# A change to a kernel

A Trainium2 kernel in Tile for eight cores. Each change is traced through the code before it is run; then its result is given, and at the end why.

## The inputs

From the reference program:

~~~python
kernel_name = 'mk_sandwich_d1_jaxref_r4_ddaa05'
_drawn_inputs = setup_float32
def setup_float32(seed: int=0):
    np.random.seed(seed)
    _w = jnp.asarray
    def _L0_attn_setup():
        import jax, jax.numpy as jnp
        import numpy as np
        import math
        D_MODEL = 512
        N_HEADS = 16
        D_HEAD = 128
        BATCH = 2
        SEQ = 512
        key = jax.random.key(0)
        ks = jax.random.split(key, 5)
        std = 0.02
        x = jax.random.normal(ks[0], (BATCH, SEQ, D_MODEL), dtype=jnp.float32)
        W_Q = std * jax.random.normal(ks[1], (N_HEADS, D_HEAD, D_MODEL), dtype=jnp.float32)
        W_K = std * jax.random.normal(ks[2], (N_HEADS, D_HEAD, D_MODEL), dtype=jnp.float32)
        W_V = std * jax.random.normal(ks[3], (N_HEADS, D_HEAD, D_MODEL), dtype=jnp.float32)
        W_O = std * jax.random.normal(ks[4], (N_HEADS, D_MODEL, D_HEAD), dtype=jnp.float32)
        return {'x': x, 'W_Q': W_Q, 'W_K': W_K, 'W_V': W_V, 'W_O': W_O}
    _L0_attn_in = _L0_attn_setup()
    def _L0_ffn_setup():
        import jax, jax.numpy as jnp
        import numpy as np
        D_MODEL = 512
        HIDDEN = int(2 * D_MODEL * 4 / 3)
        def ternary_quant(w):
            s = jnp.mean(jnp.abs(w))
            q = jnp.clip(jnp.round(w / s), -1.0, 1.0) * s
            return w + jax.lax.stop_gradient(q - w)
        key = jax.random.key(0)
        k0, k1, k2, k3 = jax.random.split(key, 4)
        x = jax.random.normal(k0, (4, 1024, D_MODEL), dtype=jnp.float32)
        std_in = 1.0 / np.sqrt(D_MODEL)
        std_h = 1.0 / np.sqrt(HIDDEN)
        w1 = jax.random.uniform(k1, (HIDDEN, D_MODEL), jnp.float32, -std_in, std_in)
        w3 = jax.random.uniform(k2, (HIDDEN, D_MODEL), jnp.float32, -std_in, std_in)
        w2 = jax.random.uniform(k3, (D_MODEL, HIDDEN), jnp.float32, -std_h, std_h)
        return {'x': x, 'w1': w1, 'w3': w3, 'w2': w2}
    _L0_ffn_in = _L0_ffn_setup()
    _d = {'L0_attn_x': _L0_attn_in['x'], 'L0_attn_W_Q': _L0_attn_in['W_Q'], 'L0_attn_W_K': _L0_attn_in['W_K'], 'L0_attn_W_V': _L0_attn_in['W_V'], 'L0_attn_W_O': _L0_attn_in['W_O'], 'L0_ffn_w1': _L0_ffn_in['w1'], 'L0_ffn_w3': _L0_ffn_in['w3'], 'L0_ffn_w2': _L0_ffn_in['w2']}
    _x0 = _d['L0_attn_x']
    _d['L0_attn_x'] = jax.random.normal(jax.random.fold_in(jax.random.key(0), 1), (2, 1024, 512), dtype=_x0.dtype)
    del _x0
    return _d
def setup_float32(seed=0):
    import zlib
    import numpy as np
    out = dict(_drawn_inputs(seed))
    spreads = {}
    factors = {}
    for name, (base, spread) in spreads.items():
        noise = np.random.default_rng([zlib.crc32(name.encode()), seed]).standard_normal(out[name].shape)
        drawn = base * np.exp(spread * noise) if base else spread * noise
        out[name] = jnp.asarray(drawn.astype(out[name].dtype))
    for name, factor in factors.items():
        out[name] = (out[name] * factor).astype(out[name].dtype)
    return out
def setup_inputs():
    return {k: jnp.asarray(v).astype(jnp.bfloat16) for k, v in setup_float32(0).items()}
~~~

## The kernel

This version passes the check below.

~~~python
import functools
import math
import ml_dtypes
import numpy as np
from concourse import bass, mybir
F32 = mybir.dt.float32
BF16 = mybir.dt.bfloat16
ALU = mybir.AluOpType
ACTF = mybir.ActivationFunctionType
AX = mybir.AxisListType
D = 512
S = 1024
HID = 1365
HPC = 4
GROUPS = [list(range(8))]
EPS = 1e-5
NCH = 11
RANGE_LO = 1e-20
RANGE_HI = 1e20
CHUNKS = ((0, 512), (512, 256), (768, 256))
def input_shard_spec():
    heads = (("core_b", "hbm"), None, None)
    return {
        "L0_attn_W_Q": heads,
        "L0_attn_W_K": heads,
        "L0_attn_W_V": heads,
        "L0_attn_W_O": heads,
    }
def kernel(tc, ins, outs):
    nc = tc.nc
    out = outs[0]
    x_rows = ins["L0_attn_x"][:, :, :].flatten_outer_dims()
    wq, wk, wv, wo = (ins["L0_attn_W_" + n] for n in "QKVO")
    w1, w3, w2 = ins["L0_ffn_w1"], ins["L0_ffn_w3"], ins["L0_ffn_w2"]
    scale = 1.0 / math.sqrt(128)
    cst = np.zeros((128, 288), np.float32)
    cst[:, 0:128] = np.eye(128)
    for p in range(128):
        cst[p, 128 + (p // 64) * 16 + p % 16] = 1.0
    cst[:, 160:288] = np.triu(np.ones((128, 128)))
    ctable = nc.inline_tensor(cst.astype(ml_dtypes.bfloat16))
    mtab = np.ones((8, 48), np.float32)
    mtab[7, : 1360 - 1317] = 0.0
    mtable = nc.inline_tensor(mtab)
    with (
        tc.tile_pool(name="const", bufs=1) as cp,
        tc.tile_pool(name="work", bufs=2) as wp,
        tc.tile_pool(name="work3", bufs=3) as wp3,
        tc.tile_pool(name="natp", bufs=3) as npl,
        tc.tile_pool(name="xnp", bufs=4) as xp,
        tc.tile_pool(name="small", bufs=8) as sp,
        tc.tile_pool(name="ps_s", bufs=2, space=bass.MemoryType.PSUM) as ps_s,
        tc.tile_pool(name="ps_f", bufs=1, space=bass.MemoryType.PSUM) as ps_f,
        tc.tile_pool(name="ps_z", bufs=2, space=bass.MemoryType.PSUM) as ps_z,
        tc.tile_pool(name="ps_m", bufs=3, space=bass.MemoryType.PSUM) as ps_m,
    ):
        cc_t = cp.tile([128, 288], BF16, name="cc_t")
        nc.sync.dma_start(out=cc_t[:], in_=ctable[:, :])
        ident = cc_t[:, 0:128]
        sel = cc_t[:, 128:160]
        tri = cc_t[:, 160:288]
        nat = {}
        def load_w(n, w, eng):
            tl = npl.tile([128, HPC, D], BF16, name="nat")
            eng.dma_start(out=tl[:], in_=w[:, :, :].rearrange("h e d -> e h d"))
            nat[n] = tl
        with tc.manual_schedule(engines={mybir.EngineType.SP, mybir.EngineType.Activation}):
            load_w("q", wq, nc.sync)
            pid = nc.partition_id(engines=[mybir.EngineType.SP, mybir.EngineType.Activation])
            base = nc.snap((pid // 4) * 1024)
            xt2 = [cp.tile([128, 2, D], BF16, name=f"x{t2}") for t2 in range(4)]
            def load_x(t2, eng):
                eng.dma_start(out=xt2[t2][:],
                              in_=x_rows[bass.ds(base + t2 * 256, 256), :].rearrange("(t p) d -> p t d", p=128))
            load_x(0, nc.scalar)
            load_x(1, nc.scalar)
            load_w("k", wk, nc.scalar)
            load_x(2, nc.sync)
            load_x(3, nc.sync)
            load_w("v", wv, nc.sync)
            offA = nc.snap(pid * 176)
            offB = nc.s_assert_within(nc.snap(pid * 176 + 128 - (pid // 7) * 43), 0, HID - 48)
            nA = cp.tile([128, 2, D], BF16, name="nA")
            nB = cp.tile([48, 2, D], BF16, name="nB")
            for m, w in ((0, w1), (1, w3)):
                nc.sync.dma_start(out=nA[:, m], in_=w[bass.ds(offA, 128), :])
                nc.sync.dma_start(out=nB[:, m], in_=w[bass.ds(offB, 48), :])
            n2 = cp.tile([128, 4, 176], BF16, name="n2")
            with nc.allow_non_contiguous_dma("w2 column slices"):
                nc.sync.dma_start(out=n2[:, :, 0:128], in_=w2[:, bass.ds(offA, 128)].rearrange("(k p) r -> p k r", p=128))
                nc.sync.dma_start(out=n2[:, :, 128:176], in_=w2[:, bass.ds(offB, 48)].rearrange("(k p) r -> p k r", p=128))
                maskp = cp.tile([48, 1], F32, name="maskp")
                nc.sync.dma_start(out=maskp[:], in_=mtable[bass.ds(pid, 1), :].rearrange("o p -> p o"))
                maskf = cp.tile([128, 48], F32, name="maskf")
                nc.sync.dma_start(out=maskf[:], in_=mtable[bass.ds(pid, 1), :].to_broadcast([128, 48]))
            wonat = npl.tile([128, HPC, D], BF16, name="nat")
            for h in range(HPC):
                nc.sync.dma_start(out=wonat[:, h].rearrange("p (k e) -> p k e", k=4),
                                  in_=wo[h, :, :].rearrange("(k p) e -> p k e", p=128))
            xo = []
            for c, (s0, w) in enumerate(CHUNKS):
                J = w // 128
                t_ = cp.tile([32 * J, D], BF16, name=f"xo{c}")
                for j in range(J):
                    for b in range(2):
                        q = j * 32 + b * 16
                        nc.sync.dma_start(out=t_[q:q + 16, :],
                                          in_=x_rows[bass.ds(pid * 16 + (b * 1024 + s0 + j * 128), 16), :])
                xo.append(t_)
        ones32 = cp.tile([128, 128], F32, name="ones32")
        nc.vector.memset(ones32[:], 1.0)
        mhalf = cp.tile([128, 1], F32, name="mhalf")
        nc.vector.memset(mhalf[:], -0.5)
        eps_t = cp.tile([128, 1], F32, name="eps_t")
        nc.vector.memset(eps_t[:], EPS)
        def copy(i, o, a):
            if i % 2 == 0:
                nc.vector.tensor_copy(out=o, in_=a)
            else:
                nc.scalar.copy(out=o, in_=a)
        def stats(src, n=128):
            st = sp.tile([n, 6], F32, name="st")
            nc.vector.bn_stats(out=st[:], in_=src)
            mv = sp.tile([n, 2], F32, name="mv")
            nc.vector.bn_aggr(out=mv[:], in_=st[:])
            return mv
        def rsqrt(out, var, eps, n):
            p = var.shape[0]
            nc.gpsimd.tensor_scalar(out=out, in0=var, scalar1=eps, scalar2=None, op0=ALU.add)
            nc.gpsimd.tensor_tensor(out=out, in0=out, in1=mhalf[0:p, 0:1].to_broadcast([p, n]), op=ALU.pow)
        def ln_stats(src, eps, n):
            mv = stats(src, n)
            rstd = sp.tile([n, 1], F32, name="rstd")
            rsqrt(rstd[:], mv[:, 1:2], eps, 1)
            return mv, rstd
        def ln_add(dst, src, res, eps, tmp, n, on_act=False):
            mv, rstd = ln_stats(src, eps, n)
            if on_act:
                yield
                nmr = sp.tile([n, 1], F32, name="nmr")
                nc.vector.scalar_tensor_tensor(out=nmr[:], in0=mv[:, 0:1], scalar=-1.0, in1=rstd[:], op0=ALU.mult,
                                               op1=ALU.mult)
                nc.scalar.activation(out=tmp, in_=src, func=ACTF.Identity, scale=rstd[:], bias=nmr[:])
                yield
                nc.vector.tensor_tensor(out=dst, in0=tmp, in1=res, op=ALU.add)
            else:
                nc.vector.tensor_scalar(out=tmp, in0=src, scalar1=mv[:, 0:1], scalar2=None, op0=ALU.subtract)
                yield
                nc.vector.scalar_tensor_tensor(out=dst, in0=tmp, scalar=rstd[:], in1=res, op0=ALU.mult, op1=ALU.add)
        xnT = cp.tile([128, 4, S], BF16, name="xnT")
        wT = {n: cp.tile([128, 4, D], BF16, name=f"w{n}T") for n in "qkv"}
        nc.vector.memset(wT["v"][:, 0, :], 0.0)
        def weight_T(n, who):
            for k in range(4):
                pt = ps_m.tile([128, 4, 128], BF16, name="pm")
                for h in range(HPC):
                    nc.tensor.transpose(pt[:, h], nat[n][:, h, k * 128:(k + 1) * 128], ident)
                copy(who, wT[n][:, k, :], pt[:].rearrange("p h e -> p (h e)"))
        def x_stats(t):
            mv = sp.tile([128, 2], F32, name="mvx")
            st = sp.tile([128, 6], F32, name="st")
            nc.vector.bn_stats(out=st[:], in_=xt2[t // 2][:, t % 2])
            nc.vector.bn_aggr(out=mv[:], in_=st[:])
            rstd = sp.tile([128, 1], F32, name="rstdx")
            rsqrt(rstd[:], mv[:, 1:2], EPS, 1)
            return t, mv, rstd
        def x_norm(t, mv, rstd):
            xn = xp.tile([128, D], BF16, name="xn")
            nc.vector.tensor_scalar(out=xn[:], in0=xt2[t // 2][:, t % 2], scalar1=mv[:, 0:1], scalar2=rstd[:],
                                    op0=ALU.subtract, op1=ALU.mult)
            return t, xn
        def x_T(t, xn):
            pt = ps_m.tile([128, 4, 128], BF16, name="pm")
            for k in range(4):
                nc.tensor.transpose(pt[:, k], xn[:, k * 128:(k + 1) * 128], ident)
            copy(1, xnT[:, :, t * 128:(t + 1) * 128], pt[:])
        def warm(n):
            p = ps_f.tile([128, 512], F32, name="pf")
            for i in range(n):
                nc.tensor.matmul(p[:], lhsT=wT["v"][:, 0, 0:128], rhs=wT["v"][:, 0, :], start=True, stop=True)
        qT = cp.tile([128, HPC, S], BF16, name="qT")
        kT = cp.tile([128, HPC, S], BF16, name="kT")
        v_sb = cp.tile([128, 8, HPC, 129], BF16, name="v_sb")
        nc.gpsimd.memset(v_sb[:, :, :, 128:129], 1.0)
        def project(n, s0, w, h, who):
            dst = qT if n == "q" else kT
            G = 512 // w
            p = ps_m.tile([128, G, w], F32, name="pm")
            for g in range(G):
                for k in range(4):
                    nc.tensor.matmul(p[:, g], lhsT=wT[n][:, k, (h + g) * 128:(h + g + 1) * 128],
                                     rhs=xnT[:, k, s0:s0 + w], start=(k == 0), stop=(k == 3))
            copy(who, dst[:, h:h + G, s0:s0 + w], p[:])
        def project_v(t, who):
            p = ps_m.tile([128, 4, 128], F32, name="pm")
            for k in range(4):
                nc.tensor.matmul(p[:].rearrange("p h e -> p (h e)"), lhsT=xnT[:, k, t * 128:(t + 1) * 128],
                                 rhs=wT["v"][:, k, :], start=(k == 0), stop=(k == 3))
            copy(who, v_sb[:, t, :, 0:128], p[:])
        woT = cp.tile([128, HPC, D], BF16, name="woT")
        def out_weight_T(heads):
            for h in heads:
                pt = ps_m.tile([128, 4, 128], BF16, name="pm")
                for k in range(4):
                    nc.tensor.transpose(pt[:, k], wonat[:, h, k * 128:(k + 1) * 128], ident)
                copy(0, woT[:, h, :], pt[:].rearrange("p k d -> p (k d)"))
        zT = cp.tile([128, HPC, S], BF16, name="zT")
        rl_all = cp.tile([128, 8, HPC], F32, name="rl_all")
        def attend(c):
            s0, w = CHUNKS[c]
            J = w // 128
            mb = s0 // 128
            nm = mb + J
            segs, banks, off = {}, [], 0
            order = list(range(mb)) + [mb + j for j in range(J)]
            if J == 4:
                order = list(range(mb)) + [mb, mb + 1, mb + 3, mb + 2]
            cur, used = [], 0
            for m in order:
                st = max(0, (m - mb) * 128)
                width = w - st
                if used + width > 512:
                    banks.append((cur, off, used))
                    off, cur, used = off + used, [], 0
                cur.append((m, st, used, width))
                segs[m] = (off + used, st)
                used += width
            banks.append((cur, off, used))
            total = off + used
            zn = cp.tile([128, J, HPC, 128], BF16, name=f"zn{J}")
            pTs, zs = {}, {}
            def score(h, b):
                if b == 0:
                    pTs[h] = wp.tile([128, total], BF16, name="pT")
                pT = pTs[h]
                cur, off, used = banks[b]
                sc = ps_s.tile([128, 512], F32, name="sc")
                for m, st, o, width in cur:
                    nc.tensor.matmul(sc[:, o:o + width], lhsT=kT[:, h, m * 128:(m + 1) * 128],
                                     rhs=qT[:, h, s0 + st:s0 + w], start=True, stop=True)
                nc.scalar.activation(out=pT[:, off:off + used], in_=sc[:, 0:used], func=ACTF.Exp, scale=scale)
                for m, st, o, width in cur:
                    if m >= mb:
                        d = pT[:, off + o:off + o + 128]
                        nc.vector.tensor_tensor(out=d, in0=d, in1=tri, op=ALU.mult)
            def mix(h, j):
                pT, jp, jj = pTs[h], j // 2, j % 2
                if jj == 0:
                    zs[h, jp] = ps_z.tile([128, 512], F32, name="z")
                z = zs[h, jp][:, 0:258].rearrange("p (j e) -> p j e", j=2)
                last = mb + j
                for m in range(last + 1):
                    o, st = segs[m]
                    o += j * 128 - st
                    nc.tensor.matmul(z[:, jj], lhsT=pT[:, o:o + 128], rhs=v_sb[:, m, h, :],
                                     start=(m == 0), stop=(m == last))
                if jj == 1:
                    rl = rl_all[:, mb + jp * 2:mb + jp * 2 + 2, h]
                    nc.vector.reciprocal(out=rl, in_=z[:, :, 128])
                    nc.vector.tensor_tensor(out=zn[:, jp * 2:jp * 2 + 2, h], in0=z[:, :, 0:128],
                                            in1=rl.unsqueeze(2).to_broadcast([128, 2, 128]), op=ALU.mult)
            def flip(j):
                pt = ps_m.tile([128, 4, 128], BF16, name="pm")
                for h in range(HPC):
                    nc.tensor.transpose(pt[:, h], zn[:, j, h], ident)
                copy(j, zT[:, :, s0 + j * 128:s0 + (j + 1) * 128], pt[:])
            steps = [functools.partial(score, 0, b) for b in range(len(banks))]
            for h in range(HPC):
                a = [functools.partial(score, h + 1, b) for b in range(len(banks))] if h + 1 < HPC else []
                z_ = [functools.partial(mix, h, j) for j in range(J)]
                while a or z_:
                    if a:
                        steps.append(a.pop(0))
                    if z_ and len(z_) >= len(a):
                        steps.append(z_.pop(0))
            return steps, [functools.partial(flip, j) for j in range(J)]
        cnt = cp.tile([1, 4], F32, name="cnt")
        cnt_all = cp.tile([1, 8, 4], F32, name="cnt_all")
        bad = cp.tile([1, 1], mybir.dt.int32, name="bad")
        def check_range():
            cc = hold["cc"]
            ok = cp.tile([128, 32], F32, name="ok")
            okc = sp.tile([128, 1], F32, name="okc")
            flat = rl_all[:].rearrange("p t h -> p (t h)")
            nc.vector.tensor_scalar(out=ok[:], in0=flat, scalar1=RANGE_LO, scalar2=None, op0=ALU.is_ge)
            nc.vector.scalar_tensor_tensor(out=ok[:], in0=flat, scalar=RANGE_HI, in1=ok[:], op0=ALU.is_le,
                                           op1=ALU.mult, accum_out=okc[:])
            yield
            p = ps_m.tile([1, 1], F32, name="pm")
            nc.tensor.matmul(p[:], lhsT=ones32[:, 0:1], rhs=okc[:], start=True, stop=True)
            yield
            nc.vector.tensor_copy(out=cnt[:], in_=p[:].to_broadcast([1, 4]))
            inc = cc.remote_dma_broadcast_einops(cnt_all[:], cnt[:], remote_sem=cc.sems[8], repeat="R p c -> S p R c")
            cc.wait_inc(cc.sems[8], inc, acquire=[cnt_all[:]], expected_ns=2000)
        def range_flag():
            tot = sp.tile([1, 1], F32, name="okt")
            nc.vector.tensor_reduce(out=tot[:], in_=cnt_all[:, :, 0], axis=AX.X, op=ALU.add)
            nc.vector.tensor_scalar(out=bad[:], in0=tot[:], scalar1=8.0 * 4096 - 0.5, scalar2=None, op0=ALU.is_lt)
            return nc.values_load(bad[0:1, 0:1], min_val=0, max_val=1)
        def attend_max(t):
            L = 128 * (t + 1)
            neg = wp.tile([128, 704], BF16, name="junk")[:, 0:128]
            nc.vector.tensor_tensor(out=neg, in0=ident, in1=tri, op=ALU.subtract)
            nc.vector.tensor_scalar(out=neg, in0=neg, scalar1=1e30, scalar2=None, op0=ALU.mult)
            zn = cp.tile([128, 4, HPC, 128], BF16, name="zn4")[:, 0]
            for h in range(HPC):
                scs = []
                mx = sp.tile([128, 2], F32, name="mx")
                nb = sp.tile([128, 1], F32, name="nb")
                l = sp.tile([128, 2], F32, name="l2")
                nc.vector.memset(l[:], 0.0)
                n = (L + 511) // 512
                for i in range(n):
                    w = min(512, L - i * 512)
                    sc = ps_s.tile([128, 512], F32, name="sc")
                    nc.tensor.matmul(sc[:, 0:w], lhsT=qT[:, h, t * 128:(t + 1) * 128],
                                     rhs=kT[:, h, i * 512:i * 512 + w], start=True, stop=True)
                    if i == n - 1:
                        nc.vector.tensor_tensor(out=sc[:, w - 128:w], in0=sc[:, w - 128:w], in1=neg, op=ALU.add)
                    nc.vector.tensor_reduce(out=mx[:, i:i + 1], in_=sc[:, 0:w], axis=AX.X, op=ALU.max)
                    scs.append((sc, w))
                nc.vector.tensor_reduce(out=nb[:], in_=mx[:, 0:n], axis=AX.X, op=ALU.max)
                nc.vector.tensor_scalar(out=nb[:], in0=nb[:], scalar1=-scale, scalar2=None, op0=ALU.mult)
                P = wp.tile([128, S], BF16, name="pT")
                for i, (sc, w) in enumerate(scs):
                    nc.scalar.activation(out=P[:, i * 512:i * 512 + w], in_=sc[:, 0:w], func=ACTF.Exp, bias=nb[:],
                                         scale=scale, accum_out=l[:, i:i + 1])
                rl = sp.tile([128, 1], F32, name="rlm")
                nc.vector.tensor_reduce(out=rl[:], in_=l[:], axis=AX.X, op=ALU.add)
                nc.vector.reciprocal(out=rl[:], in_=rl[:])
                PT = wp.tile([128, S], BF16, name="pT")
                for m0 in range(0, t + 1, 4):
                    n = min(4, t + 1 - m0)
                    pt = ps_m.tile([128, 4, 128], BF16, name="pm")
                    for m in range(n):
                        nc.tensor.transpose(pt[:, m], P[:, (m0 + m) * 128:(m0 + m + 1) * 128], ident)
                    nc.vector.tensor_copy(out=PT[:, m0 * 128:(m0 + n) * 128], in_=pt[:, 0:n].rearrange("p m q -> p (m q)"))
                z = ps_z.tile([128, 512], F32, name="z")
                for m in range(t + 1):
                    nc.tensor.matmul(z[:, 0:128], lhsT=PT[:, m * 128:(m + 1) * 128], rhs=v_sb[:, m, h, 0:128],
                                     start=(m == 0), stop=(m == t))
                nc.vector.tensor_scalar(out=zn[:, h], in0=z[:, 0:128], scalar1=rl[:], scalar2=None, op0=ALU.mult)
            pt = ps_m.tile([128, 4, 128], BF16, name="pm")
            for h in range(HPC):
                nc.tensor.transpose(pt[:, h], zn[:, h], ident)
            nc.vector.tensor_copy(out=zT[:, :, t * 128:(t + 1) * 128], in_=pt[:])
        sends = {}
        def out_project(c, j):
            s0, w = CHUNKS[c]
            if j == 0:
                sends[c] = npl.tile([128, w // 128, D], BF16, name="nat")
            p = ps_m.tile([128, 512], F32, name="pm")
            for h in range(HPC):
                nc.tensor.matmul(p[:], lhsT=zT[:, h, s0 + j * 128:s0 + (j + 1) * 128], rhs=woT[:, h, :],
                                 start=(h == 0), stop=(h == HPC - 1))
            copy(j, sends[c][:, j], p[:])
        def trade(c):
            recv = recvs[c]
            cc = hold["cc"]
            inc = cc.remote_dma_broadcast_einops(recv[:], sends[c][:], remote_sem=cc.sems[2 + c],
                                                 rearrange="R (S a) j d -> S (R a) j d")
            cc.wait_inc(cc.sems[2 + c], inc, acquire=[recv[:]], expected_ns=2500)
            return recv
        def exchange(c):
            for j in range(CHUNKS[c][1] // 128):
                out_project(c, j)
            return trade(c)
        fw = {}
        def ffn_sums():
            nc.vector.tensor_tensor(out=n2[:, :, 128:176], in0=n2[:, :, 128:176],
                                    in1=maskf[:].unsqueeze(1).to_broadcast([128, 4, 48]), op=ALU.mult)
            asum = cp.tile([128, 4], F32, name="asum")
            asumB = cp.tile([48, 2], F32, name="asumB")
            junk = wp.tile([128, 704], BF16, name="junk")
            for m in range(2):
                nc.scalar.activation(out=junk[0:48, 0:512], in_=nB[:, m], func=ACTF.Abs, scale=maskp[:],
                                     accum_out=asumB[:, m:m + 1])
            nc.vector.tensor_reduce(out=asum[:, 0:2], in_=nA[:], axis=AX.X, op=ALU.add, apply_absolute_value=True)
            nc.scalar.activation(out=junk[:], in_=n2[:].rearrange("p k r -> p (k r)"), func=ACTF.Abs,
                                 accum_out=asum[:, 2:3])
            nc.vector.tensor_tensor(out=asum[0:48, 0:2], in0=asum[0:48, 0:2], in1=asumB[:], op=ALU.add)
            hold["asum"] = asum
        def ffn_total():
            asum = hold["asum"]
            pm = ps_m.tile([1, 3], F32, name="pm")
            nc.tensor.matmul(pm[:], lhsT=ones32[:, 0:1], rhs=asum[:, 0:3], start=True, stop=True)
            tot_mine = cp.tile([1, 4], F32, name="tot_mine")
            nc.gpsimd.memset(tot_mine[:], 0.0)
            nc.vector.tensor_copy(out=tot_mine[:, 0:3], in_=pm[:])
            cc = hold["cc"]
            inc = cc.remote_dma_broadcast_einops(tot_all[:], tot_mine[:], remote_sem=cc.sems[0], repeat="R p c -> S p R c")
            cc.wait_inc(cc.sems[0], inc, acquire=[tot_all[:]], expected_ns=2000)
        def ffn_scales():
            tot = cp.tile([1, 4], F32, name="tot")
            nc.vector.tensor_reduce(out=tot[:], in_=tot_all[:].rearrange("p r c -> p c r"), axis=AX.X, op=ALU.add)
            yield
            pm2 = ps_m.tile([128, 4], F32, name="pm")
            nc.tensor.matmul(pm2[:], lhsT=ones32[0:1, :], rhs=tot[:], start=True, stop=True)
            yield
            s_all = cp.tile([128, 3], F32, name="s_all")
            nc.vector.tensor_scalar(out=s_all[:], in0=pm2[:, 0:3], scalar1=1.0 / (HID * D), scalar2=None, op0=ALU.mult)
            inv_s = cp.tile([128, 3], F32, name="inv_s")
            nc.vector.reciprocal(out=inv_s[:], in_=s_all[:])
            inv_sB = cp.tile([48, 2], F32, name="inv_sB")
            nc.vector.tensor_scalar(out=inv_sB[:], in0=inv_s[0:48, 0:2], scalar1=maskp[:], scalar2=None, op0=ALU.mult)
            def ternarize(ap, sc):
                nc.vector.tensor_scalar(out=ap, in0=ap, scalar1=sc, scalar2=192.0, op0=ALU.mult, op1=ALU.add)
                nc.vector.tensor_scalar(out=ap, in0=ap, scalar1=191.0, scalar2=193.0, op0=ALU.max, op1=ALU.min)
            for m in range(2):
                yield
                ternarize(nA[:, m], inv_s[:, m:m + 1])
                ternarize(nB[:, m], inv_sB[:, m:m + 1])
            yield
            ternarize(n2[:], inv_s[:, 2:3])
            yield
            half_s1 = cp.tile([128, 1], F32, name="half_s1")
            nc.vector.tensor_scalar(out=half_s1[:], in0=s_all[:, 0:1], scalar1=0.5, scalar2=None, op0=ALU.mult)
            epsf = cp.tile([128, 1], F32, name="epsf")
            nc.vector.tensor_tensor(out=epsf[:], in0=inv_s[:, 0:1], in1=inv_s[:, 1:2], op=ALU.mult)
            nc.vector.tensor_tensor(out=epsf[:], in0=epsf[:], in1=inv_s[:, 2:3], op=ALU.mult)
            nc.vector.tensor_tensor(out=epsf[:], in0=epsf[:], in1=epsf[:], op=ALU.mult)
            nc.vector.tensor_scalar(out=epsf[:], in0=epsf[:], scalar1=4.0 * EPS, scalar2=None, op0=ALU.mult)
            fw.update(half_s1=half_s1, epsf=epsf)
        w13m = cp.tile([128, 2 * 4 * 176], BF16, name="w13m")
        w2mA = cp.tile([128, D], BF16, name="w2mA")
        w2mB = cp.tile([48, D], BF16, name="w2mB")
        def unbias(out, in_):
            nc.vector.tensor_scalar(out=out, in0=in_, scalar1=192.0, scalar2=None, op0=ALU.subtract)
        def ffn_flip13(m):
            pt = ps_m.tile([128, 704], BF16, name="pm")
            for k in range(4):
                nc.tensor.transpose(pt[:, k * 128:(k + 1) * 128], nA[:, m, k * 128:(k + 1) * 128], ident)
                nc.tensor.transpose(pt[:, 512 + k * 48:560 + k * 48], nB[:, m, k * 128:(k + 1) * 128], ident[0:48, 0:48])
            unbias(w13m[:, m * 512:(m + 1) * 512], pt[:, 0:512])
            unbias(w13m[:, 1024 + m * 192:1024 + (m + 1) * 192], pt[:, 512:704])
        def ffn_flip2():
            for n, lo, dst in ((128, 0, w2mA), (48, 128, w2mB)):
                pt = ps_m.tile([n, 4, 128], BF16, name="pm")
                for k in range(4):
                    nc.tensor.transpose(pt[:, k], n2[:, k, lo:lo + n], ident)
                unbias(dst[:], pt[:].rearrange("p k d -> p (k d)"))
        def ffn_gather():
            cc = hold["cc"]
            inc = cc.remote_dma_broadcast_einops(w13[:], w13m[:], remote_sem=cc.sems[1], repeat="R p f -> S p R f")
            inc += cc.remote_dma_broadcast_einops(w2a[:], w2mA[:], remote_sem=cc.sems[1],
                                                  repeat="R p d -> S p R d")
            inc += cc.remote_dma_broadcast_einops(w2b[:], w2mB[:], remote_sem=cc.sems[1],
                                                  repeat="R (i j) d -> S (R j) i d", sizes={"i": 3})
            cc.wait_inc(cc.sems[1], inc, acquire=[w13[:], w2a[:], w2b[:]], expected_ns=13000)
        w13B = cp.tile([128, 8, 3, 8, 16], BF16, name="w13B")
        def ffn_repack():
            for i in range(3):
                nc.vector.tensor_copy(
                    out=w13B[:, :, i],
                    in_=w13[:, :, 1024:1408].rearrange("p r (m i j) -> p m i r j", m=8, i=3)[:, :, i],
                )
            def w13_chunk(i, m, k):
                if i < 8:
                    o = m * 512 + k * 128
                    return w13[:, i, o:o + 128]
                return w13B[:, m * 4 + k, i - 8].rearrange("p r j -> p (r j)")
            fw.update(chunk=w13_chunk, w2a=w2a, w2b=w2b)
        kept = {}
        def ffn_pre(c, recv):
            s0, w = CHUNKS[c]
            J = w // 128
            T = 32 * J
            acc = ps_f.tile([T, 512], F32, name="pf")
            for j in range(J):
                nc.tensor.matmul(acc[j * 32:(j + 1) * 32, :], lhsT=sel, rhs=recv[:, j, :], start=True, stop=True)
            x1 = wp3.tile([T, D], F32, name="x1")
            th_t = wp.tile([128, 512], F32, name="th")
            yield from ln_add(x1[:], acc[:], xo[c][:], EPS, th_t[0:T, :], T)
            mv, rstd = ln_stats(x1[:], EPS, T)
            yield
            xn2 = wp.tile([T, D], BF16, name="xn2")
            nc.vector.tensor_scalar(out=xn2[:], in0=x1[:], scalar1=mv[:, 0:1], scalar2=rstd[:],
                                    op0=ALU.subtract, op1=ALU.mult)
            yield
            pt = ps_f.tile([128, 4, T], BF16, name="pf")
            for k in range(4):
                nc.tensor.transpose(pt[:, k], xn2[:, k * 128:(k + 1) * 128], ident[0:T, 0:T])
            xn2T = wp.tile([128, 4, T], BF16, name="xn2T")
            nc.scalar.copy(out=xn2T[:], in_=pt[:])
            kept[c] = (x1, xn2T)
        def ffn_h(c, g, grp):
            xn2T = kept[c][1]
            T = CHUNKS[c][1] // 4
            G = 512 // T
            i0 = grp * G
            n = min(G, NCH - i0)
            h1 = ps_s.tile([128, G, T], F32, name="sc")
            h3 = ps_m.tile([128, G, T], F32, name="pm")
            for m, hp in ((1, h3), (0, h1)):
                for i in range(n):
                    for k in range(4):
                        nc.tensor.matmul(hp[:, i], lhsT=fw["chunk"](i0 + i, m, k),
                                         rhs=xn2T[:, k, :], start=(k == 0), stop=(k == 3))
            th_t = wp.tile([128, 512], F32, name="th")
            th = th_t[:].rearrange("p (g t) -> p g t", t=T)[:, 0:n]
            pr_t = wp.tile([128, 512], F32, name="pr")
            pr = pr_t[:].rearrange("p (g t) -> p g t", t=T)[:, 0:n]
            nc.scalar.copy(out=pr, in_=h3[:, 0:n])
            nc.scalar.activation(out=th, in_=h1[:, 0:n], func=ACTF.Tanh, scale=fw["half_s1"][:])
            yield
            nc.vector.tensor_tensor(out=pr, in0=h1[:, 0:n], in1=pr, op=ALU.mult)
            nc.vector.scalar_tensor_tensor(out=g[:, i0:i0 + n], in0=th, scalar=1.0, in1=pr, op0=ALU.add, op1=ALU.mult)
        def ffn_y(c, g):
            T = CHUNKS[c][1] // 4
            y = ps_z.tile([T, 512], F32, name="z")
            for i in range(NCH):
                rhs = fw["w2a"][:, i, :] if i < 8 else fw["w2b"][:, i - 8, :]
                nc.tensor.matmul(y[:], lhsT=g[:, i], rhs=rhs, start=(i == 0), stop=(i == NCH - 1))
            return y
        def ffn_post(c, y, on_act=False):
            x1 = kept[c][0]
            s0, w = CHUNKS[c]
            J = w // 128
            T = 32 * J
            th_t = wp.tile([128, 512], F32, name="th")
            fin = wp.tile([T, D], BF16, name="fin")
            yield from ln_add(fin[:], y[:], x1[:], fw["epsf"][0:T, :], th_t[0:T, :], T, on_act)
            every = everys[c]
            cc = hold["cc"]
            inc = cc.remote_dma_broadcast_einops(every, fin[:], remote_sem=cc.sems[5 + c], repeat="R p f -> S p R f")
            cc.wait_inc(cc.sems[5 + c], inc, acquire=[every], expected_ns=3500)
            for j in range(J):
                for b in range(2):
                    o = s0 + j * 128
                    q = j * 32 + b * 16
                    eng = nc.sync if (j + b) % 2 == 0 or c < 2 else nc.scalar
                    eng.dma_start(out=out[b, o:o + 128, :].rearrange("(r a) d -> a r d", r=8),
                                  in_=every[q:q + 16, :, :])
        hold = {}
        def program():
            ET = mybir.EngineType
            ALL4 = {ET.PE, ET.DVE, ET.Activation, ET.Pool}
            with tc.manual_schedule(engines=ALL4):
                warm(8)
                weight_T("q", 1)
                warm(8)
                t0 = x_stats(0)
                t1 = x_stats(1)
                x_T(*x_norm(*t0))
                t2 = x_stats(2)
                x_T(*x_norm(*t1))
                weight_T("k", 1)
                project("q", 0, 256, 0, 1)
                t3 = x_stats(3)
                n2_ = x_norm(*t2)
                project("q", 0, 256, 2, 1)
                x_T(*n2_)
                project("k", 0, 256, 0, 1)
                t4 = x_stats(4)
                n3 = x_norm(*t3)
                project("k", 0, 256, 2, 1)
                x_T(*n3)
                t5 = x_stats(5)
                n4 = x_norm(*t4)
                project("q", 256, 256, 0, 1)
                project("q", 256, 256, 2, 1)
                x_T(*n4)
                t6 = x_stats(6)
                n5 = x_norm(*t5)
                t7 = x_stats(7)
                n6 = x_norm(*t6)
                n7 = x_norm(*t7)
                project("k", 256, 256, 0, 0)
                x_T(*n5)
                project("k", 256, 256, 2, 0)
                weight_T("v", 0)
                x_T(*n6)
                x_T(*n7)
                ffn_sums()
                for t in range(4):
                    project_v(t, t)
                ffn_total()
                P_ = functools.partial
                y, gens = {}, {}
                g = [wp3.tile([128, NCH, CHUNKS[c][1] // 4], BF16, name="g") for c in range(3)]
                def go(key, make=None, *a):
                    if make is not None:
                        gens[key] = make(*a)
                    next(gens[key], None)
                def pre(c, first=False):
                    go(("pre", c), *((ffn_pre, c, recvs[c]) if first else ()))
                def h_(c, grp, first=False):
                    go(("h", c, grp), *((ffn_h, c, g[c], grp) if first else ()))
                def mix_y(c):
                    y[c] = ffn_y(c, g[c])
                def post(c, first=False):
                    go(("post", c), *((ffn_post, c, y[c], c < 2) if first else ()))
                def run(steps, at):
                    for i, st in enumerate(steps):
                        st()
                        for f in at.get(i, ()):
                            f()
                proj = [P_(project, n, 512, 512, h, 1) for h in range(HPC) for i, n in enumerate("qk")]
                sc_ = P_(go, "scale")
                steps, flips = attend(0)
                run(steps, {1: [proj[0]], 4: [proj[1]], 7: [proj[2]], 10: [proj[3]], 12: [P_(go, "scale", ffn_scales)],
                            13: [proj[4]], 14: [sc_], 15: [sc_], 16: [sc_, proj[5]], 17: [sc_], 18: [sc_], 19: [sc_],
                            21: [proj[6]], 23: [P_(ffn_flip13, 0)], 25: [proj[7]], 26: [P_(ffn_flip13, 1)]})
                V = [P_(project_v, t, 1) for t in range(8)]
                V[4]()
                ffn_flip2()
                ffn_gather()
                V[5]()
                flips[0]()
                steps, flips1 = attend(1)
                out0 = [P_(out_project, 0, j) for j in range(4)]
                run(steps, {0: [flips[1]], 1: [V[6]], 3: [V[7]], 4: [P_(out_weight_T, range(2))],
                            6: [flips[2]], 7: [P_(out_weight_T, range(2, 4))], 8: [flips[3]], 9: [out0[0]],
                            11: [out0[1]], 13: [out0[2]], 17: [out0[3]], 18: [P_(trade, 0)]})
                steps, flips2 = attend(2)
                run(steps, {1: [flips1[0]], 2: [flips1[1]], 4: [P_(out_project, 1, 0)], 5: [ffn_repack],
                            6: [P_(out_project, 1, 1), P_(trade, 1)],
                            10: [P_(pre, 0, True)], 12: [P_(pre, 0)], 14: [P_(pre, 0)],
                            20: [P_(pre, 0), P_(pre, 1, True)], 22: [P_(h_, 0, 0, True)]})
                h_(0, 0)
                flips2[0]()
                h_(0, 1, True)
                flips2[1]()
                h_(0, 1)
                pre(1)
                out_project(2, 0)
                out_project(2, 1)
                trade(2)
                pre(1)
                h_(0, 2, True)
                pre(1)
                h_(0, 2)
                pre(2, True)
                mix_y(0)
                pre(2)
                h_(1, 0, True)
                h_(1, 1, True)
                pre(2)
                h_(1, 0)
                h_(1, 1)
                post(0, True)
                pre(2)
                h_(2, 0, True)
                post(0)
                post(0)
                h_(2, 1, True)
                h_(2, 0)
                mix_y(1)
                h_(2, 1)
                go("check", check_range)
                post(1, True)
                mix_y(2)
                go("check")
                go("check")
                post(1)
                post(1)
                post(2, True)
                post(2)
        def redo():
            for t in range(8):
                attend_max(t)
            for c in range(3):
                for _ in ffn_pre(c, exchange(c)):
                    pass
                g = wp3.tile([128, NCH, CHUNKS[c][1] // 4], BF16, name="g")
                for grp in range(3 if c == 0 else 2):
                    for _ in ffn_h(c, g, grp):
                        pass
                for _ in ffn_post(c, ffn_y(c, g)):
                    pass
        recvs = [cp.tile([128, w // 128, D], BF16, name=f"recv{c}") for c, (s0, w) in enumerate(CHUNKS)]
        every0 = cp.tile([128, 8, D], BF16, name="every0")
        every1 = cp.tile([128, 8, D], BF16, name="every1")
        everys = [every0[:], every1[0:64], every1[64:128]]
        tot_all = cp.tile([1, 8, 4], F32, name="tot_all")
        w13 = cp.tile([128, 8, 1408], BF16, name="w13")
        w2a = cp.tile([128, 8, D], BF16, name="w2a")
        w2b = cp.tile([128, 3, D], BF16, name="w2b")
        shared = [t[:] for t in recvs + [every0, every1, tot_all, cnt_all, w13, w2a, w2b]]
        with tc.collective(replica_groups=GROUPS, shared_outs=shared, sems=9) as cc:
            hold["cc"] = cc
            program()
        with tc.If(range_flag() > 0):
            shared = [t[:] for t in recvs + [every0, every1]]
            with tc.collective(replica_groups=GROUPS, shared_outs=shared, sems=9) as cc:
                hold["cc"] = cc
                redo()
~~~

## The check

Each version is built for the chip and then run in the instruction-level simulator with its race detector on. The run must end, and the outputs must be finite and agree with the reference within bounds. A version can fail by a data race, a semaphore race, a deadlock, NaN or inf, wrong values, a read of memory that it has not written, or a refusal by the build. The simulator fills memory that was never written with NaN and refuses most reads of bytes that still belong to an earlier tile. Tile gives a tile its slot at its first write; tiles of one tag take their slots in the order in which the code first writes them, while other ready work may be reordered; a deadlock over slots is found when the kernel is built.

## Change 1, to the kernel above

~~~diff
--- before.py
+++ after.py
@@ -144,6 +144,7 @@
                 yield
                 nc.vector.tensor_tensor(out=dst, in0=tmp, in1=res, op=ALU.add)
             else:
+                yield
                 nc.vector.tensor_scalar(out=tmp, in0=src, scalar1=mv[:, 0:1], scalar2=None, op0=ALU.subtract)
                 yield
                 nc.vector.scalar_tensor_tensor(out=dst, in0=tmp, scalar=rstd[:], in1=res, op0=ALU.mult, op1=ALU.add)
@@ -409,6 +410,7 @@
             for m in range(2):
                 yield
                 ternarize(nA[:, m], inv_s[:, m:m + 1])
+                yield
                 ternarize(nB[:, m], inv_sB[:, m:m + 1])
             yield
             ternarize(n2[:], inv_s[:, 2:3])
@@ -450,6 +452,7 @@
         w13B = cp.tile([128, 8, 3, 8, 16], BF16, name="w13B")
         def ffn_repack():
             for i in range(3):
+                yield
                 nc.vector.tensor_copy(
                     out=w13B[:, :, i],
                     in_=w13[:, :, 1024:1408].rearrange("p r (m i j) -> p m i r j", m=8, i=3)[:, :, i],
@@ -471,6 +474,7 @@
             x1 = wp3.tile([T, D], F32, name="x1")
             th_t = wp.tile([128, 512], F32, name="th")
             yield from ln_add(x1[:], acc[:], xo[c][:], EPS, th_t[0:T, :], T)
+            yield
             mv, rstd = ln_stats(x1[:], EPS, T)
             yield
             xn2 = wp.tile([T, D], BF16, name="xn2")
@@ -582,8 +586,11 @@
                     if make is not None:
                         gens[key] = make(*a)
                     next(gens[key], None)
-                def pre(c, first=False):
-                    go(("pre", c), *((ffn_pre, c, recvs[c]) if first else ()))
+                def pre(c, n=1):
+                    if ("pre", c) not in gens:
+                        gens["pre", c] = ffn_pre(c, recvs[c])
+                    for _ in range(n):
+                        go(("pre", c))
                 def h_(c, grp, first=False):
                     go(("h", c, grp), *((ffn_h, c, g[c], grp) if first else ()))
                 def mix_y(c):
@@ -598,47 +605,51 @@
                 proj = [P_(project, n, 512, 512, h, 1) for h in range(HPC) for i, n in enumerate("qk")]
                 sc_ = P_(go, "scale")
                 steps, flips = attend(0)
-                run(steps, {1: [proj[0]], 4: [proj[1]], 7: [proj[2]], 10: [proj[3]], 12: [P_(go, "scale", ffn_scales)],
-                            13: [proj[4]], 14: [sc_], 15: [sc_], 16: [sc_, proj[5]], 17: [sc_], 18: [sc_], 19: [sc_],
-                            21: [proj[6]], 23: [P_(ffn_flip13, 0)], 25: [proj[7]], 26: [P_(ffn_flip13, 1)]})
+                run(steps, {1: [proj[0]], 4: [proj[1]], 7: [proj[2]], 10: [proj[3]], 11: [P_(go, "scale", ffn_scales)],
+                            13: [proj[4], sc_], 14: [sc_], 16: [proj[5], sc_], 17: [sc_], 18: [sc_], 19: [proj[6], sc_],
+                            21: [sc_], 22: [P_(ffn_flip13, 0)], 24: [proj[7], P_(ffn_flip13, 1)]})
                 V = [P_(project_v, t, 1) for t in range(8)]
                 V[4]()
                 ffn_flip2()
                 ffn_gather()
                 V[5]()
                 flips[0]()
+                rep = P_(go, "rep")
                 steps, flips1 = attend(1)
                 out0 = [P_(out_project, 0, j) for j in range(4)]
-                run(steps, {0: [flips[1]], 1: [V[6]], 3: [V[7]], 4: [P_(out_weight_T, range(2))],
+                run(steps, {0: [flips[1]], 1: [V[6]], 2: [sc_], 3: [V[7]], 4: [P_(out_weight_T, range(2))],
                             6: [flips[2]], 7: [P_(out_weight_T, range(2, 4))], 8: [flips[3]], 9: [out0[0]],
                             11: [out0[1]], 13: [out0[2]], 17: [out0[3]], 18: [P_(trade, 0)]})
                 steps, flips2 = attend(2)
-                run(steps, {1: [flips1[0]], 2: [flips1[1]], 4: [P_(out_project, 1, 0)], 5: [ffn_repack],
-                            6: [P_(out_project, 1, 1), P_(trade, 1)],
-                            10: [P_(pre, 0, True)], 12: [P_(pre, 0)], 14: [P_(pre, 0)],
-                            20: [P_(pre, 0), P_(pre, 1, True)], 22: [P_(h_, 0, 0, True)]})
+                pre0, pre1, pre2 = (P_(pre, c) for c in range(3))
+                run(steps, {1: [flips1[0]], 2: [flips1[1]], 4: [P_(out_project, 1, 0)],
+                            5: [P_(out_project, 1, 1)], 6: [P_(trade, 1)], 7: [pre0], 9: [pre0], 11: [pre0], 13: [pre0],
+                            15: [P_(go, "rep", ffn_repack), rep], 17: [pre0], 18: [rep], 20: [rep], 22: [pre0],
+                            21: [pre1]})
+                h_(0, 0, True)
+                pre(1)
                 h_(0, 0)
                 flips2[0]()
-                h_(0, 1, True)
                 flips2[1]()
-                h_(0, 1)
-                pre(1)
                 out_project(2, 0)
                 out_project(2, 1)
                 trade(2)
-                pre(1)
+                pre(1, 2)
+                h_(0, 1, True)
+                h_(0, 1)
                 h_(0, 2, True)
                 pre(1)
                 h_(0, 2)
-                pre(2, True)
+                pre(1)
+                h_(1, 0, True)
+                pre(2, 2)
                 mix_y(0)
-                pre(2)
-                h_(1, 0, True)
+                h_(1, 0)
                 h_(1, 1, True)
-                pre(2)
-                h_(1, 0)
+                pre(2, 2)
                 h_(1, 1)
                 post(0, True)
+                pre(2)
                 pre(2)
                 h_(2, 0, True)
                 post(0)
@@ -655,6 +666,7 @@
                 post(1)
                 post(1)
                 post(2, True)
+                post(2)
                 post(2)
         def redo():
             for t in range(8):
~~~

### Trace

1. The hunks in order.
 - `ln_add`: a yield is added between `ln_stats` and `tensor_scalar` on the path without `on_act`.
 - `ffn_scales`: a yield is added between the `nA` and `nB` ternarize calls.
 - `ffn_repack`: a yield is added per copy, so it becomes a generator.
 - `ffn_pre`: a yield is added before the second `ln_stats`.
 - `pre`: it creates its generator on first use and advances it n times.
 - `program`: new positions for the "scale", "rep", `pre`, `h_` and `post` pieces. Tags touched include "pf" (`ps_f`, one slot), "pm", "sc", "th", "xn2".

2. Do the "scale" advances cover all of `ffn_scales`? Its pieces are now: 1 `tot`, 2 the `pm2` matmul, 3 `s_all`/`inv_s`/`inv_sB`, 4 `nA` 0, 5 `nB` 0, 6 `nA` 1, 7 `nB` 1, 8 `n2`, 9 `half_s1`/`epsf`/`fw.update`.
 `attend(0)` packs widths 512, 384+128, 256 into 3 banks, so it has 3 + 3·7 + 4 = 28 steps, and keys up to 24 all run.
 The calls fall at 11, 13, 14, 16, 17, 18, 19, 21, which are pieces 1 to 8. `ffn_flip13(0)` at 22 needs 4 and 5, `ffn_flip13(1)` at 24 needs 6 and 7, and `ffn_flip2` needs 8.
 Piece 9 runs at step 2 of `attend(1)`, before any `fw["half_s1"]`. `pm2` is written at 13 and read at 14, with no other "pm" tile between. The order holds.

3. Does `ffn_repack` finish before `fw["chunk"]` is used? Its pieces are: 1 nothing, 2 copy 0, 3 copy 1, 4 copy 2 and `fw.update`. `attend(2)` has banks of 256+256 three times and 256+128, so 4 banks and 4 + 3·6 + 2 = 24 steps, 0 to 23.
 The "rep" advances are two at 15, one at 18, one at 20, which makes four. `h_(0, 0, True)` follows `run`, so the names and `w13B` exist by then.

4. The pieces of `ffn_pre` are now six:
 - 1: `acc` matmuls and its `ln_stats`;
 - 2: `tensor_scalar` from `acc` into `th_t`, the last read of `acc`;
 - 3: the write of `x1`;
 - 4: `ln_stats` of `x1`;
 - 5: `xn2`;
 - 6: `pt = ps_f.tile(... name="pf")`, four transposes, the `xn2T` copy and `kept[c]`.

 Chunk 0 advances at 7, 9, 11, 13, 17, 22, six in all, so `kept[0]` is set before `h_(0, 0, True)`. Chunk 1 advances at 21, then `pre(1)`, `pre(1, 2)`, `pre(1)`, `pre(1)`, six, before `h_(1, 0, True)`. Chunk 2 advances 2 + 2 + 1 + 1, six, before `h_(2, 0, True)`. No piece is missing.

5. What order do these give the single "pf" slot? The pool is `tc.tile_pool(name="ps_f", bufs=1, ...)`, and both `acc` and `pt` carry "pf".
 The dict lists `22: [pre0]` before `21: [pre1]`, but `run` enumerates the steps, so 21 runs first.
 First writes to "pf": `acc` of chunk 0 at step 7; `acc` of chunk 1 at step 21 (piece 1 of `pre1`); `pt` of chunk 0 at step 22 (piece 6 of `pre0`).
 At step 21 the slot is obtainable, because chunk 0's `acc` had its last read at step 9 (piece 2).
 At step 22 `pt` needs the release of chunk 1's `acc`. That tile's last reader is piece 2 of chunk 1, the `tensor_scalar` issued by the first `pre(1)`, after `h_(0, 0, True)`. In the earlier version, `20: [P_(pre, 0), P_(pre, 1, True)]` wrote `pt` first and the new `acc` afterwards.

6. Can that later VectorE read still go ahead while the transposes are held? `with tc.manual_schedule(engines=ALL4)` covers PE, DVE, Activation and Pool, so their streams keep the written order.
 PE after step 21: `mix(3, 0)` at 22, then the transposes of `pt` (held for the slot), then `mix(3, 1)` at step 23, then the matmuls of `h_(0, 0, True)`.
 DVE after step 21: `mix(3, 0)` adds nothing, since `jj == 0`. Step 23 adds `nc.vector.reciprocal(out=rl, in_=z[:, :, 128])` and the normalising `tensor_tensor`. Only then comes `tensor_scalar` of chunk 1's piece 2.
 The reciprocal reads both halves of `z`, so it needs the `mix(3, 1)` matmuls. Those stand behind the transposes on PE. The Trainium skill's TensorE page says matmuls start and complete in program order and that only weight loads are pulled ahead; its PSUM page has VectorE's queue as strict FIFO.
 The cycle is: transposes of `pt` → slot release by `tensor_scalar` → DVE order behind the reciprocal → `mix(3, 1)` matmuls → PE order behind the transposes. Nothing in it depends on timing.

7. Could another slot or an earlier release break the cycle? `bufs=1` leaves no second "pf" slot. A release depends on every accessor of the tile, and chunk 1's `acc` has two: `bn_stats` in piece 1 and the `tensor_scalar` in piece 2. The second is the one out of reach. The other "pf" user, `warm`, ends long before.

8. Remaining places. `post(2)` takes the path without `on_act`, now three pieces: statistics, subtraction, then the add with the broadcast and output DMAs. `post(2, True)` and two `post(2)` run all three. Posts 0 and 1 keep three pieces each.
 "th" has two slots. `h_(0, 0, True)` writes one and piece 2 of chunk 1 the other; `h_(0, 0)` and piece 3 read both before `h_(0, 1, True)` writes the next. With `h_(1, 0, True)`, chunk 2's piece 2 and `h_(1, 1, True)`, the reader `h_(1, 0)` precedes the third.
 `redo` exhausts each generator with `for`, so extra yields there change nothing.

9. Weighing: the piece counts all agree, and the one fault found is the swapped "pf" order at steps 21 and 22. It closes a wait cycle between PE and DVE on every schedule that keeps the written engine orders, and a cycle over slots shows when the kernel is built. The forecast is a deadlock, met before any value is computed.

Verdict before the run: it deadlocks (chance of passing: 3 in 100).

### Result

The version deadlocked.

~~~text
concourse.bass_interp.DeadlockException: Deadlock detected!
Tile pf_1262 (needed by I-1263, InstMatmult from kernel.py::486) is waiting for a slot of tag 'pf' (without tag= or offset=, a tile's tag is its name) of pool 'ps_f' (bufs=1); all of that tag's slots are held by pf_1242.
If the tiles on a line above must be live at the same time, raise bufs= for their tag or give some of them another tag.
Core 0, ins I-1264, InstMatmult from kernel.py::486 deadlocked waiting for instruction I-1263, InstMatmult from kernel.py::486 to start in instruction I-1264
Core 0, ins I-1265, InstMatmult from kernel.py::486 deadlocked waiting for instruction I-1263, InstMatmult from kernel.py::486 to start in instruction I-1265
Core 0, ins I-1268, InstTensorCopy from kernel.py::488 deadlocked waiting for instruction I-1264, InstMatmult from kernel.py::486 to complete in instruction I-1268
Core 0, ins I-1268, InstTensorCopy from kernel.py::488 deadlocked waiting for instruction I-1266, InstMatmult from kernel.py::486 to complete in instruction I-1268
Core 0, ins I-1268, InstTensorCopy from kernel.py::488 deadlocked waiting for instruction I-1265, InstMatmult 
~~~

## Trying a fix

Steps 5 to 7 of the trace found this fault. `pf_1262` is `pt` of chunk 0, written by `I-1263` at step 22 of `attend(2)`; `pf_1242` is likely `acc` of chunk 1, from step 21. The repair must put `pre0` before `pre1`.

~~~diff
--- before.py
+++ after.py
@@ -625,6 +625,6 @@
                 run(steps, {1: [flips1[0]], 2: [flips1[1]], 4: [P_(out_project, 1, 0)],
                             5: [P_(out_project, 1, 1)], 6: [P_(trade, 1)], 7: [pre0], 9: [pre0], 11: [pre0], 13: [pre0],
-                            15: [P_(go, "rep", ffn_repack), rep], 17: [pre0], 18: [rep], 20: [rep], 22: [pre0],
-                            21: [pre1]})
+                            15: [P_(go, "rep", ffn_repack), rep], 17: [pre0], 18: [rep], 20: [rep], 21: [pre0],
+                            22: [pre1]})
                 h_(0, 0, True)
                 pre(1)
~~~

Chunk 0's transposes now take "pf" at step 21, long after the last read of its `acc`, and the `xn2T` copy follows at once. Chunk 1's `acc` at step 22 waits only for that copy. Each chunk still gets six pieces, and the later order is `pt` of chunk 1, then `acc` and `pt` of chunk 2. "th", "sc" and "z" keep at most two live tiles. A second fault hidden behind the deadlock is the remaining risk, and looks small. Chance of passing: 93 in 100.

The patched version passed the check.

The run confirms that the swap clears the deadlock and that no second fault follows in the check; the patched version was not run on a chip. The patch cures the fault and keeps every added yield. It gives up chunk 1's start at step 21, now step 22. The sentence before the run that the repair must put `pre0` before `pre1` is too strong. By the code, a second `pre1` at step 21 would also release that `acc` in time; no run tested this.

## Why change 1 failed

The deciding rule is that a tile cannot take a one-slot tag before the last use of the tag's previous tile, and that last use must not stand behind the waiting instruction through the fixed engine orders and the data dependences. It comes from `bufs=1`, `manual_schedule(engines=ALL4)` and the message. Before the change, `20: [P_(pre, 0), P_(pre, 1, True)]` protected these lines: chunk 0's `pt` was written first.

On a chip. The build stops while the instructions are being ordered, so no program exists and nothing reaches a chip.

The trace in hindsight. Steps 5 and 6 decided it: the order of the first writes to "pf", and the path through both engines back to the transposes. The recounted pieces (nine of `ffn_scales`, four of `ffn_repack`, six of `ffn_pre`) and the 28 and 24 steps of `attend` agree with the code. One detail of step 7 is false: the two accessors it counts are only the readers of chunk 1's `acc`, and the two matmuls that write it are accessors too; the release still waits for the `tensor_scalar`, so the verdict is untouched. The message settles the tag, the pool and the waiting matmult; the part shown does not print the DVE half of the cycle, which rests on the code. The patched version changed only the order of those two pieces and passed.

To carry over. When generator pieces are re-spaced in a hand-ordered schedule, list the first writes and last uses of each one-slot tag in issue order, taking the steps by number and not by their place in the dict. Where a tile is first written before the previous holder's last use in that order, check that this last use does not stand behind the waiting write through any chain of engine orders and data dependences; if it does, the program deadlocks.
